# A change to a kernel

A Trainium2 kernel in Tile. Each change is traced through the code before it is run; then its result is given, and at the end why.

## The inputs

From the reference program:

~~~python
kernel_name = 'mk_adaln_d1_jaxref_r4_04c994'
~~~

The reference program's inputs, by name, type and shape:

~~~text
L0_attn_hidden_states: float32 [4, 512, 512]
L0_attn_Wq: float32 [512, 384]
L0_attn_Wk: float32 [512, 384]
L0_attn_Wv: float32 [512, 768]
L0_attn_Wa: float32 [512, 6]
L0_attn_Wb: float32 [512, 6]
L0_attn_Wg: float32 [512, 768]
L0_attn_Wo: float32 [768, 512]
L0_attn_conv_wq: float32 [384, 4]
L0_attn_conv_wk: float32 [384, 4]
L0_attn_conv_wv: float32 [768, 4]
L0_attn_A_log: float32 [6]
L0_attn_dt_bias: float32 [6]
L0_attn_norm_weight: float32 [128]
L0_ffn_w_gate: float32 [2048, 512]
L0_ffn_w_up: float32 [2048, 512]
L0_ffn_w_down: float32 [512, 2048]
L0_c: float32 [4, 512]
L0_wmod: float32 [512, 3072]
~~~

## The kernel

This version passes the check below. Lines that stand in the diff are not repeated here, as marked.

~~~python
from contextlib import ExitStack
import concourse.bass as bass
import concourse.tile as tile
from concourse import mybir
from concourse.masks import make_identity
from concourse._compat import with_exitstack
F32 = mybir.dt.float32
AF = mybir.ActivationFunctionType
ALU = mybir.AluOpType
AX = mybir.AxisListType
PSUM = bass.MemoryType.PSUM
DRAM = bass.MemoryType.DRAM
P = 128
B, T, D = 4, 512, 512
H, DK, DV = 6, 64, 128
FF = 2048
NT = T // P
C = 64
NC = T // C
S = 32
# ... lines 21 to 26 stand in the diff
FAR = -30000.0
NEVER = -3.0e38
@with_exitstack
def adaln_block(
    ctx: ExitStack,
    tc: tile.TileContext,
    x: bass.AP,
    w_q: bass.AP,
    w_k: bass.AP,
    w_v: bass.AP,
    w_ab: bass.AP,
    w_g: bass.AP,
    w_o: bass.AP,
    conv_q: bass.AP,
    conv_k: bass.AP,
    conv_v: bass.AP,
    a_log: bass.AP,
    dt_bias: bass.AP,
    norm_weight: bass.AP,
    w_gate_t: bass.AP,
    w_up_t: bass.AP,
    w_down_t: bass.AP,
    c_t: bass.AP,
    w_mod: bass.AP,
    out: bass.AP,
):
    nc = tc.nc
# ... lines 54 to 60 stand in the diff
    ident = const.tile([P, P], F32, name="ident")
    make_identity(nc, ident)
    eps = const.tile([P, 1], F32, name="eps")
# ... lines 64 to 77 stand in the diff
    pool.memset(blk[C:P, C:P], 1.0)
    upto = wpool.tile([P, P], F32, name="upto")
    pool.affine_select(
        out=upto, in_=blk, pattern=[[1, P]], compare_op=ALU.is_ge, fill=0.0, base=0,
        channel_multiplier=-1,
    )
    start = wpool.tile([P, NC, C + 1], F32, name="start")
    pool.memset(start, NEVER)
    for par in range(2):
        v = start[par * C : (par + 1) * C, par::2, 1:]
        pool.memset(v, 0.0)
        pool.affine_select(
# ... lines 90 to 96 stand in the diff
                t[lo : lo + C, :, 1, :], ident[lo : lo + C, None, lo : lo + C].broadcast_to([C, NT, C])
            )
    kpad = stat.tile([P, 2, NC, C], F32, name="kpad")
    pool.memset(kpad, 0.0)
    qpad = stat.tile([P, 2, NC + 1, C], F32, name="qpad")
    pool.memset(qpad, 0.0)
    for u in range(2):
        us = slice(u * C, (u + 1) * C)
        pool.tensor_copy(qpad[us, u, NC, :], ident[us, us])
    inv_t = [stat.tile([P, NC, 2, C], F32, name=f"inv_t{i}") for i in range(2)]
    for t in inv_t:
        pool.memset(t, 0.0)
    t11 = stat.tile([P, NC, 2, S], F32, name="t11")
    t22 = stat.tile([P, NC, 2, S], F32, name="t22")
    pool.memset(t11, 0.0)
    pool.memset(t22, 0.0)
    xs_ = stat.tile([P, NC, 2, C], F32, name="xs_")
    pool.memset(xs_, 0.0)
    for par in range(2):
        r0 = par * C + S
        pool.tensor_copy(
            xs_[r0 : r0 + S, :, par, S:], ident[r0 : r0 + S, None, r0 : r0 + S].broadcast_to([S, NC, S])
        )
    sc8 = [stat.tile([P, H, NC], F32, name=f"sc8_{i}") for i in range(2)]
    y8 = [stat.tile([P, H, NC], F32, name=f"y8_{i}") for i in range(2)]
    for i in range(2):
        pool.memset(sc8[i], 1.0)
        pool.memset(y8[i], 0.0)
    gd = [dr.tile([H, NC, C + 1], F32, name=f"gd{i}", bufs=1) for i in range(2)]
    yd = [dr.tile([H, NC, C], F32, name=f"yd{i}", bufs=1) for i in range(2)]
    far = stat.tile([H, NC, 1], F32, name="far")
    pool.memset(far, FAR)
    for t in gd:
# ... lines 130 to 136 stand in the diff
            pt = pm[:, : KD * B].rearrange("p (t b) -> p t b", b=B)
            for t in range(KD):
                for k in range(KD):
                    pe.matmul(
                        pt[:, t, :], wm[:, k, t * P : (t + 1) * P], sc_t[:, k, :],
                        start=(k == 0), stop=(k == KD - 1),
                    )
            vec.tensor_scalar_add(mod_t[:, MOD[j]], pt, 1.0 if j in (1, 4) else 0.0)
            return
        for k in range(KD):
            pe.matmul(pm[:B, :], sc_t[:, k, :], wm[:, k, :], start=(k == 0), stop=(k == KD - 1))
        val = w2.tile([P, D], F32, tag="acc", bufs=3, name=f"val{j}")[:B]
        vec.tensor_copy(val, pm[:B, :])
        mag = w2.tile([P, D], F32, tag="tmp", bufs=2, name=f"mag{j}")[:B]
        vec.scalar_tensor_tensor(mag, val, -1.0, val, ALU.mult, ALU.max)
        vec.tensor_scalar(val, val, 0.0, 2.0, ALU.is_ge, ALU.mult)
        vec.tensor_scalar_add(val, val, -1.0)
        vec.scalar_tensor_tensor(mag, mag, 0.25, val, ALU.max, ALU.mult)
        sp.dma_start(gate_d[j // 3], mag)
    modulation(1)
    modulation(0)
    def load(pool_, src, n, name, **kw):
        t = pool_.tile([P, KD, n], F32, name=name, **kw)
        sp.dma_start(t, src.rearrange("(k p) f -> p k f", p=P))
        return t
# ... lines 162 to 174 stand in the diff
        sp.dma_start(cw[nm], src.rearrange("(n p) i -> p n i", p=P))
    neg_a = wpool.tile([P, H], F32, name="neg_a")
    sp.dma_start(neg_a, a_log.partition_broadcast(P))
    act.activation(neg_a, neg_a, AF.Exp)
    pool.tensor_scalar(neg_a, neg_a, -1.0, None, ALU.mult)
    dtb = wpool.tile([P, H], F32, name="dtb")
# ... lines 181 to 219 stand in the diff
                pe.matmul(
                    pv[:, c, :], ht[:, k, c * P : (c + 1) * P], wab[:, k, :],
                    start=(k == 0), stop=(k == KD - 1),
                )
        def small(nm):
            return w2.tile([P, H, NT], F32, tag=nm, bufs=1, name=f"{nm}{b}")
        z, e, t, t2, s, beta = (small(n) for n in ("z", "e", "t", "t2", "s", "beta"))
        gy = w2.tile([P, 2, H, NT], F32, tag="gy", bufs=1, name=f"gy{b}")
        g, y = gy[:, 0], gy[:, 1]
        vec.tensor_tensor(
            z, pv[:, :, 0:H].rearrange("p c h -> p h c"),
            dtb[:, :, None].broadcast_to([P, H, NT]), ALU.add,
        )
        act.activation(beta, pv[:, :, H : 2 * H].rearrange("p c h -> p h c"), AF.Exp, scale=-1.0)
        vec.tensor_scalar_add(beta, beta, 1.0)
        vec.reciprocal(beta, beta)
        vec.scalar_tensor_tensor(e, z, -1.0, z, ALU.mult, ALU.max)
        act.activation(e, e, AF.Exp, scale=-1.0)
        vec.tensor_scalar_add(t, e, 2.0)
        vec.reciprocal(t, t)
        vec.tensor_mul(t, t, e)
        vec.tensor_mul(t2, t, t)
        vec.tensor_scalar_mul(s, t2, 1.0 / 17.0)
        for n in (15.0, 13.0, 11.0, 9.0, 7.0, 5.0, 3.0):
            vec.scalar_tensor_tensor(s, s, 1.0 / n, t2, ALU.add, ALU.mult)
        vec.scalar_tensor_tensor(s, s, 1.0, t, ALU.add, ALU.mult)
        vec.tensor_scalar_max(z, z, 0.0)
        vec.scalar_tensor_tensor(s, s, 2.0, z, ALU.mult, ALU.add)
        vec.tensor_tensor(g, s, neg_a[:, :, None].broadcast_to([P, H, NT]), ALU.mult)
# ... lines 249 to 255 stand in the diff
            for par in range(2):
                r = slice(par * C, (par + 1) * C)
                pool.tensor_scalar(dst[r, :, par::2], src[r], f, None, ALU.mult)
        pgt = ps.tile([P, 512], F32, tag="tr", bufs=1, name=f"pgt{b}")
        pe.transpose(pgt[: 2 * n, :P], gyf, ident)
        gyt = w2.tile([2 * n, P], F32, tag="gyt", bufs=1, name=f"gyt{b}")
        act.copy(gyt, pgt[: 2 * n, :P])
        sp.dma_start(
            gd[b % 2].rearrange("h (c a) i -> (h c) a i", a=2)[:, :, 1:],
            gyt[:n].rearrange("p (a i) -> p a i", a=2),
        )
        sp.dma_start(yd[b % 2].rearrange("h (c a) i -> (h c) (a i)", a=2), gyt[n:])
    def conv_silu(w, col, taps, tcol, ht, nm):
        pp = ps.tile([P, T], F32, tag="mm", name=f"pp_{nm}")
        for k in range(KD):
            pe.matmul(
                pp, w[:, k, col * P : (col + 1) * P], ht[:, k, :], start=(k == 0), stop=(k == KD - 1)
            )
        acc = w2.tile([P, T], F32, tag="acc", bufs=3, name=f"acc_{nm}")
        act.activation(acc, pp, AF.Copy, scale=taps[:, tcol, TAPS - 1 : TAPS])
        for i in range(1, TAPS):
            vec.scalar_tensor_tensor(
                acc[:, i:], pp[:, : T - i], taps[:, tcol, TAPS - 1 - i : TAPS - i], acc[:, i:],
                ALU.mult, ALU.add,
            )
        act.activation(acc, acc, AF.Silu)
        return acc
# ... lines 283 to 289 stand in the diff
        return sq
    ex, at = {}, {}
# ... lines 292 to 302 stand in the diff
                ef, ef, start.rearrange("p c i -> p (c i)"), FAR, ALU.add, ALU.max
            )
            act.activation(ef, ef, AF.Exp)
            pool.tensor_tensor(
                e[:, :, 1:], e[:, :, 1:], sc8[b % 2][:, h, :, None].broadcast_to([P, NC, C]), ALU.mult
            )
            ex[b, h] = e
        yield
        r = unit_norm(kt, 1.0, f"k{n}")
        kf = k_[:, :, 0::2, :]
        vec.tensor_mul(
            kf, kt.rearrange("p (c a i) -> p c a i", a=2, i=C), r.rearrange("p (c a i) -> p c a i", a=2, i=C)
        )
        for u in range(2):
# ... lines 317 to 328 stand in the diff
                    start=True, stop=True,
                )
            vec.tensor_tensor(
                a[:, u * NT : (u + 1) * NT].rearrange("p g a i -> p (g a) i"),
                pa.rearrange("p c (a i) -> p (c a) i", a=2), ex[b, 2 * p + u][:, :, 1:], ALU.mult,
            )
        half = H * NT * 4 // NP
        for r in range(4):
            rows = slice(r * S, (r + 1) * S)
            sp.dma_start(
                ad[b][p * half : (p + 1) * half].rearrange("(g r) j i -> r j g i", r=4)[r],
                a[rows, :, r // 2, (r % 2) * S : (r % 2 + 1) * S],
            )
# ... lines 342 to 350 stand in the diff
        yield
        for j in range(1, S - 1):
            m = S - 1 - j
            v = tmp[:, : m * j].rearrange("p (i c) -> p i c", c=j)
            vec.tensor_tensor(
                v, pm[:, j, j + 1 :, None].broadcast_to([n, m, j]),
                t[:, j : j + 1, :j].broadcast_to([n, m, j]), ALU.mult,
            )
            vec.tensor_add(t[:, j + 1 :, :j], t[:, j + 1 :, :j], v)
            if j % 5 == 0:
                yield
        vec.tensor_copy(pm, t.rearrange("p i c -> p c i"))
        td[b] = dr.tile([n, S, S], F32, tag="td", name=f"td{b}")
        ttd[b] = dr.tile([n, S, S], F32, tag="ttd", name=f"ttd{b}")
        sp.dma_start(td[b], t)
# ... lines 366 to 390 stand in the diff
            h = 2 * p + u
            for par in range(2):
                sp.dma_start(
# ... lines 394 to 400 stand in the diff
            us = slice(u * C, (u + 1) * C)
            eng = vec if u == 0 else pool
            eng.tensor_mul(
                qpad[us, u, :NC, :], qt[us].rearrange("p (c i) -> p c i", i=C),
                r[us].rearrange("p (c i) -> p c i", i=C),
            )
        yield
        vts = []
        for u in range(2):
            vts.append(conv_silu(wv, u, cw["v"], 2 * p + u, ht, f"v{n}_{u}"))
            yield
        rs = []
        for half in range(2):
            rt = w2.tile([P, 2, 2, 2, DV], F32, tag="r", bufs=3, name=f"r{n}_{half}")
            pvt = ps.tile([P, 2, 2, P], F32, tag="tr", bufs=1, name=f"pvt{n}_{half}")
            for u in range(2):
                for c in range(2):
                    cs = slice((2 * half + c) * P, (2 * half + c + 1) * P)
                    pe.transpose(pvt[:, u, c, :], vts[u][:, cs], ident)
            for par in range(2):
                rows = slice(par * C, (par + 1) * C)
                act.activation(
                    rt[rows, :, par].rearrange("p c u v -> p u c v"), pvt[rows], AF.Copy, scale=-1.0
                )
            if half == 0:
                pool.memset(rt[C:P, 0, 0], 0.0)
            rs.append(rt)
        yield
        ls, yk = {}, {}
        for u in range(2):
# ... lines 431 to 442 stand in the diff
                    l[:, :, 1:3, :], pcr[:, :, :, 0, :],
                    e[:, cs, 1:].rearrange("p (c a) i -> p c a i", a=2), ALU.mult,
                )
                vec.tensor_tensor(
                    l[:, :, 0:4:3, :], pcr[:, :, :, 1, :],
                    e[:, cs, C : C + 1].rearrange("p (c a) i -> p c a i", a=2).broadcast_to([P, 2, 2, C]),
                    ALU.mult,
                )
                y = w2.tile([P, 4, C], F32, tag="yk", bufs=4, name=f"yk{n}_{u}_{half}")
                vec.tensor_tensor(
                    y, pc[:, :, 1, :], y8[b % 2][:, h, cs, None].broadcast_to([P, 4, C]), ALU.mult
                )
                ls[u, half], yk[u, half] = l, y
            yield
        sg = w2.tile([P, 2, T], F32, tag="sg", bufs=1, name=f"sg{n}")
        for u in range(2):
            pg = ps.tile([P, T], F32, tag="mm", name=f"pg{n}_{u}")
            for k in range(KD):
                pe.matmul(
                    pg, wg[:, k, u * DV : (u + 1) * DV], ht[:, k, :], start=(k == 0), stop=(k == KD - 1)
                )
            act.activation(sg[:, u, :], pg, AF.Silu)
            yield
        it = inv_t[(NP * b + p) % 2]
        third = H * NT * 4 // NP
        tb, ttb = (
            t[b][p * third : (p + 1) * third].rearrange("(g r) i c -> r i g c", r=4) for t in (td, ttd)
        )
        for par in range(2):
            r0 = par * C
# ... lines 473 to 490 stand in the diff
                    pw[:, c], yk[u, half][:, 2 * i : 2 * i + 2, :], it[:, u * NT + c],
                    start=True, stop=True,
                )
            gs = slice(u * NT, (u + 1) * NT)
            vec.tensor_copy(it[C:P, gs, 0, :], pw[0:C, :, 0, :])
            act.copy(it[0:C, gs, 1, :], pw[C:P, :, 1, :])
        yield
        return dict(b=b, p=p, r=rs, l=ls, it=it, sg=sg)
    def scan(st, ot):
        b, p = st["b"], st["p"]
        n = f"{b}_{p}"
        rs, it = st["r"], st["it"]
        for half in range(2):
            o = w2.tile([P, 2, 2, DV], F32, tag="o", bufs=2, name=f"o{n}_{half}")
            for i in range(4):
                c = 4 * half + i
                t, par = divmod(i, 2)
# ... lines 508 to 518 stand in the diff
                        start=True, stop=True,
                    )
                if c < NC - 1:
                    nh, ni = divmod(c + 1, 4)
# ... lines 523 to 529 stand in the diff
            vec.tensor_reduce(ms, osq, AX.X, ALU.add)
            act.activation(ms, ms, AF.Sqrt, scale=1.0 / DV, bias=eps)
            vec.reciprocal(ms, ms)
            pool.tensor_tensor(of, of, ms[:, :, None].broadcast_to([P, 4, DV]), ALU.mult)
            pot = ps.tile([P, 2, 2, P], F32, tag="tr", bufs=1, name=f"pot{n}_{half}")
            for u in range(2):
                for t in range(2):
                    pe.transpose(pot[:, u, t, :], o[:, t, u, :], ident)
            hs = slice(half * 2 * P, (half + 1) * 2 * P)
            vec.scalar_tensor_tensor(
                ot[:, 2 * p : 2 * p + 2, hs], pot.rearrange("p u t v -> p u (t v)"), nw,
                st["sg"][:, :, hs], ALU.mult, ALU.mult,
# ... lines 542 to 573 stand in the diff
        if p == 0:
            outs[b] = w1.tile([P, H, T], F32, tag="ot", name=f"ot{b}")
# ... lines 576 to 662 stand in the diff
    import concourse.bacc as bacc
    from concourse.bass_utils import run_bass_kernel_spmd
    a = {k: np.asarray(v) for k, v in inputs.items()}
    laid_out = [
        ("x", a[_PRE + "hidden_states"]),
        ("w_q", a[_PRE + "Wq"]),
        ("w_k", a[_PRE + "Wk"]),
        ("w_v", a[_PRE + "Wv"]),
        ("w_ab", np.concatenate([a[_PRE + "Wa"], a[_PRE + "Wb"]], axis=1)),
        ("w_g", a[_PRE + "Wg"]),
        ("w_o", a[_PRE + "Wo"]),
        ("conv_q", a[_PRE + "conv_wq"]),
        ("conv_k", a[_PRE + "conv_wk"]),
        ("conv_v", a[_PRE + "conv_wv"]),
        ("a_log", a[_PRE + "A_log"]),
        ("dt_bias", a[_PRE + "dt_bias"]),
        ("norm_weight", a[_PRE + "norm_weight"]),
        ("w_gate_t", a["L0_ffn_w_gate"].T),
        ("w_up_t", a["L0_ffn_w_up"].T),
        ("w_down_t", a["L0_ffn_w_down"].T),
        ("c_t", a["L0_c"].T),
        ("w_mod", a["L0_wmod"]),
    ]
    nc = bacc.Bacc("TRN2", target_bir_lowering=False, num_devices=1)
    arrays, args = {}, []
    for name, v in laid_out:
        v = np.ascontiguousarray(v)
        arrays[f"in_{name}_dram"] = v
        args.append(
            nc.dram_tensor(f"in_{name}_dram", v.shape, mybir.dt.from_np(v.dtype), kind="ExternalInput").ap()
        )
    out = nc.dram_tensor("out_dram", (B, T, D), F32, kind="ExternalOutput").ap()
    with tile.TileContext(nc) as tc:
        adaln_block(tc, *args, out)
    r = run_bass_kernel_spmd(nc, [arrays], core_ids=[0])
    return r.results[0]["out_dram"]
~~~

## The check

Each version is built for the chip and then run in the instruction-level simulator with its race detector on. The run must end, and the outputs must be finite and agree with the reference within bounds. A version can fail by a data race, a semaphore race, a deadlock, NaN or inf, wrong values, a read of memory that it has not written, or a refusal by the build. The simulator fills memory that was never written with NaN and refuses most reads of bytes that still belong to an earlier tile. Tile gives a tile its slot at its first write; tiles of one tag take their slots in the order in which the code first writes them, while other ready work may be reordered; a deadlock over slots is found when the kernel is built.

## Change 1, to the kernel above

~~~diff
--- before.py
+++ after.py
@@ -21,6 +21,7 @@
 KD = D // P
 NP = H // 2
 NF = FF // P
+NQ = 4
 TAPS = 4
 EPS = 1e-5
 G_FLOOR = -1000.0
@@ -54,7 +55,6 @@
     vec, act, pool, pe, sp = nc.vector, nc.scalar, nc.gpsimd, nc.tensor, nc.sync
     const = ctx.enter_context(tc.tile_pool(name="const", bufs=1))
     dram = ctx.enter_context(tc.tile_pool(name="dram", bufs=1, space=DRAM))
-    xmid = [dram.tile([T, D], F32, name=f"xmid{b}") for b in range(B)]
     gate_d = dram.tile([2, B, D], F32, name="gate_d")
     sc_t = const.tile([P, KD, B], F32, name="sc_t")
     sp.dma_start(sc_t, c_t.rearrange("(k p) b -> p k b", p=P))
@@ -64,14 +64,13 @@
     pool.memset(eps, EPS)
     mod_t = const.tile([P, 4, KD, B], F32, name="mod_t")
     MOD = {0: 0, 1: 1, 3: 2, 4: 3}
-    attn = ExitStack()
-    wpool = attn.enter_context(tc.tile_pool(name="wpool", bufs=1))
-    stat = attn.enter_context(tc.tile_pool(name="stat", bufs=1))
-    big = attn.enter_context(tc.tile_pool(name="big", bufs=2))
-    w1 = attn.enter_context(tc.tile_pool(name="w1", bufs=1))
-    w2 = attn.enter_context(tc.tile_pool(name="w2", bufs=2))
-    dr = attn.enter_context(tc.tile_pool(name="dr", bufs=2, space=DRAM))
-    ps = attn.enter_context(tc.tile_pool(name="ps", bufs=2, space=PSUM))
+    wpool = ctx.enter_context(tc.tile_pool(name="wpool", bufs=1))
+    stat = ctx.enter_context(tc.tile_pool(name="stat", bufs=1))
+    w1 = ctx.enter_context(tc.tile_pool(name="w1", bufs=1))
+    w2 = ctx.enter_context(tc.tile_pool(name="w2", bufs=2))
+    fp = ctx.enter_context(tc.tile_pool(name="fp", bufs=2))
+    dr = ctx.enter_context(tc.tile_pool(name="dr", bufs=2, space=DRAM))
+    ps = ctx.enter_context(tc.tile_pool(name="ps", bufs=2, space=PSUM))
     blk = wpool.tile([P, P], F32, name="blk")
     pool.memset(blk, 0.0)
     pool.memset(blk[0:C, 0:C], 1.0)
@@ -90,7 +89,7 @@
             out=v, in_=v, pattern=[[0, NC // 2], [1, C]], compare_op=ALU.is_equal, fill=NEVER,
             base=0, channel_multiplier=-1,
         )
-    ki = [stat.tile([P, NT, 3, C], F32, name=f"ki{i}") for i in range(4)]
+    ki = [stat.tile([P, NT, 3, C], F32, name=f"ki{i}") for i in range(NP)]
     for t in ki:
         for lo in (0, C):
             pool.tensor_copy(
@@ -130,7 +129,7 @@
         sp.dma_start(t[:, :, 0:1], far)
     act.activation(sc_t, sc_t, AF.Silu)
     def modulation(j):
-        wm = big.tile([P, KD, D], F32, tag="big", name=f"wm{j}")
+        wm = w1.tile([P, KD, D], F32, tag=f"ht{j % 2}", name=f"wm{j}")
         sp.dma_start(wm, w_mod[:, j * D : (j + 1) * D].rearrange("(k p) f -> p k f", p=P))
         pm = ps.tile([P, 512], F32, tag="mm", name=f"pm{j}")
         if j in MOD:
@@ -162,13 +161,12 @@
     def load_x(b):
         ts = []
         for c in range(NT):
-            t = w2.tile([P, D], F32, tag="xt", bufs=4, name=f"xt{b}_{c}")
+            t = w2.tile([P, D], F32, tag="xn", bufs=4, name=f"xt{b}_{c}")
             sp.dma_start(t, x[b, c * P : (c + 1) * P, :])
             ts.append(t)
         return ts
     x0 = load_x(0)
     wab = load(wpool, w_ab, 2 * H, "wab")
-    wk = load(wpool, w_k, H * DK, "wk")
     cw = {}
     for nm, src, n in (("q", conv_q, NP), ("k", conv_k, NP), ("v", conv_v, H)):
         cw[nm] = wpool.tile([P, n, TAPS], F32, name=f"conv_{nm}")
@@ -181,39 +179,40 @@
     sp.dma_start(dtb, dt_bias.partition_broadcast(P))
     nw = wpool.tile([P, 1], F32, name="nw")
     sp.dma_start(nw, norm_weight.rearrange("(p o) -> p o", o=1))
-    wq = load(wpool, w_q, H * DK, "wq")
-    wo = wpool.tile([P, H, D], F32, name="wo")
-    sp.dma_start(wo, w_o.rearrange("(h p) f -> p h f", p=P))
-    def gate_rows(wp, which, b):
-        g = wp.tile([P, D], F32, tag="gate", bufs=1, name=f"gate{which}_{b}")
+    def gate_rows(which, b):
+        g = w1.tile([P, D], F32, tag=f"gate{which}", name=f"gate{which}_{b}")
         sp.dma_start(g, gate_d[which, b].partition_broadcast(P))
         return g
-    def normed_t(pp, wp, hp, b, which, xts, inplace):
-        ht = hp.tile([P, KD, T], F32, tag="big", name=f"ht{which}_{b}")
+    def normed_t(b, which, xts):
+        ht = w1.tile([P, KD, T], F32, tag=f"ht{which}", name=f"ht{which}_{b}")
+        xns = []
         for c in range(NT):
             xt = xts[c]
-            st = wp.tile([P, vec.BN_STATS_DIM], F32, tag="st", name=f"st{which}_{b}_{c}")
+            st = w2.tile([P, vec.BN_STATS_DIM], F32, tag="st", name=f"st{which}_{b}_{c}")
             vec.bn_stats(st, xt)
-            mv = wp.tile([P, vec.BN_AGGR_DIM], F32, tag="mv", name=f"mv{which}_{b}_{c}")
+            mv = w2.tile([P, vec.BN_AGGR_DIM], F32, tag="mv", name=f"mv{which}_{b}_{c}")
             vec.bn_aggr(mv, st)
-            rstd = wp.tile([P, 1], F32, tag="rstd", name=f"rstd{which}_{b}_{c}")
+            rstd = w2.tile([P, 1], F32, tag="rstd", name=f"rstd{which}_{b}_{c}")
             act.activation(rstd, mv[:, 1:2], AF.Sqrt, bias=eps)
             vec.reciprocal(rstd, rstd)
-            xn = xt if inplace else wp.tile([P, D], F32, tag="xn", name=f"xn{which}_{b}_{c}")
+            xn = xt
+            if which == 1:
+                xn = w2.tile([P, D], F32, tag="xn", bufs=4, name=f"xn{b}_{c}")
             vec.tensor_scalar(xn, xt, mv[:, 0:1], rstd, ALU.subtract, ALU.mult)
-            pt = pp.tile([P, KD, P], F32, tag="tr", bufs=1, name=f"pxt{which}_{b}_{c}")
-            for k in range(KD):
-                pe.transpose(pt[:, k, :], xn[:, k * P : (k + 1) * P], ident)
-            for k in range(KD):
-                act.activation(
-                    ht[:, k, c * P : (c + 1) * P], pt[:, k, :], AF.Identity,
-                    bias=mod_t[:, 2 * which, k, b : b + 1],
-                    scale=mod_t[:, 2 * which + 1, k, b : b + 1],
-                )
+            xns.append(xn)
+            yield
+        for k in range(KD):
+            pt = ps.tile([P, NT, P], F32, tag="tr", bufs=1, name=f"pxt{which}_{b}_{k}")
+            for c in range(NT):
+                pe.transpose(pt[:, c, :], xns[c][:, k * P : (k + 1) * P], ident)
+            act.activation(
+                ht[:, k, :], pt.rearrange("p c i -> p (c i)"), AF.Identity,
+                bias=mod_t[:, 2 * which, k, b : b + 1], scale=mod_t[:, 2 * which + 1, k, b : b + 1],
+            )
             yield
         return ht
     def head_scalars(b, ht):
-        pab = ps.tile([P, 512], F32, tag="prep", name=f"pab{b}")
+        pab = ps.tile([P, 512], F32, tag="mm", name=f"pab{b}")
         pv = pab[:, : NT * 2 * H].rearrange("p (c h) -> p c h", h=2 * H)
         for c in range(NT):
             for k in range(KD):
@@ -249,7 +248,7 @@
         vec.tensor_scalar_max(g, g, G_FLOOR)
         n = H * NT
         gyf = gy.rearrange("p a h c -> p (a h c)")
-        pd = ps.tile([P, 512], F32, tag="prep", name=f"pd{b}")
+        pd = ps.tile([P, 512], F32, tag="mm", name=f"pd{b}")
         pe.matmul(pd[:, :n], upto, gyf[:, :n], start=True, stop=True)
         act.activation(gyf[:, n:], pd[:, :n], AF.Exp)
         for dst, src, f in ((sc8[b % 2], beta, -1.0), (y8[b % 2], y, 1.0)):
@@ -283,7 +282,7 @@
     def unit_norm(t, scale, nm):
         sq = w2.tile([P, T], F32, tag="sq", bufs=1, name=f"sq_{nm}")
         pool.tensor_mul(sq, t, t)
-        pn = ps.tile([P, T], F32, tag="prep", name=f"pn_{nm}")
+        pn = ps.tile([P, T], F32, tag="mm", name=f"pn_{nm}")
         pe.matmul(pn, blk, sq, start=True, stop=True)
         act.activation(sq, pn, AF.Sqrt, scale=scale)
         vec.reciprocal(sq, sq)
@@ -292,11 +291,12 @@
     ad, td, ttd = {}, {}, {}
     def keys(b, p, ht):
         n = f"{b}_{p}"
-        k_ = ki[(NP * b + p) % 4]
-        kt = conv_silu(wk, p, cw["k"], p, ht, f"k{n}")
+        k_ = ki[p]
+        wk = load(w2, w_k[:, p * P : (p + 1) * P], P, f"wk{n}", tag="wkq")
+        kt = conv_silu(wk, 0, cw["k"], p, ht, f"k{n}")
         for u in range(2):
             h = 2 * p + u
-            e = w2.tile([P, NC, C + 1], F32, tag="ex", bufs=7, name=f"ex{b}_{h}")
+            e = w2.tile([P, NC, C + 1], F32, tag="ex", bufs=H, name=f"ex{b}_{h}")
             ef = e.rearrange("p c i -> p (c i)")
             sp.dma_start(ef, gd[b % 2][h].rearrange("c i -> (c i)").partition_broadcast(P))
             vec.tensor_tensor_scan(
@@ -317,12 +317,12 @@
             us = slice(u * C, (u + 1) * C)
             pool.tensor_copy(kpad[us, u].rearrange("p (c a) i -> p c a i", a=2), kf[us])
         yield
-        a = w2.tile([P, NC, 2, C], F32, tag="at", bufs=4, name=f"at{n}")
+        a = w2.tile([P, NC, 2, C], F32, tag="at", bufs=NP, name=f"at{n}")
         at[b, p] = a
         if p == 0:
             ad[b] = dr.tile([H * NT * 4, S, S], F32, tag="ad", name=f"ad{b}")
         for u in range(2):
-            pa = ps.tile([P, NT, P], F32, tag="prep", name=f"pa{n}_{u}")
+            pa = ps.tile([P, NT, P], F32, tag="mm", name=f"pa{n}_{u}")
             for c in range(NT):
                 pe.matmul(
                     pa[:, c, :], kpad[:, u, 2 * c : 2 * c + 2, :], k_[:, c, 0::2, :],
@@ -342,9 +342,9 @@
         yield
     def inverses(b):
         n = H * NT * 4
-        pm = w1.tile([n, S, S], F32, tag="pm", name=f"pm_{b}")
+        pm = w2.tile([P, S, S], F32, tag="r", bufs=3, name=f"pm_{b}")[:n]
         sp.dma_start(pm, ad[b])
-        t = w1.tile([n, S, S], F32, tag="ti", name=f"ti_{b}")
+        t = w2.tile([P, S, S], F32, tag="r", bufs=3, name=f"ti_{b}")[:n]
         tmp = w1.tile([n, S * S // 4], F32, tag="tip", name=f"tip_{b}")
         vec.tensor_copy(t, pm.rearrange("p j i -> p i j"))
         vec.memset(t.rearrange("p i j -> p (i j)")[:, :: S + 1], 1.0)
@@ -366,25 +366,20 @@
         sp.dma_start(ttd[b], pm)
         yield
     hts = {}
-    def ahead(b, part):
-        if part == 0:
-            xts = x0 if b == 0 else load_x(b)
-            hts[b] = yield from normed_t(ps, w2, big, b, 0, xts, True)
-            head_scalars(b, hts[b])
-            if b == 0:
-                for j in (2, 3, 4, 5):
-                    modulation(j)
-            yield
-            yield from keys(b, 0, hts[b])
-        elif part == 1:
-            yield from keys(b, 1, hts[b])
-            yield from keys(b, 2, hts[b])
-        else:
-            yield from inverses(b)
+    def first_part(b):
+        hts[b] = yield from normed_t(b, 0, x0 if b == 0 else load_x(b))
+        head_scalars(b, hts[b])
+        if b == 0:
+            for j in (2, 3, 4, 5):
+                modulation(j)
+        yield
+        for p in range(NP):
+            yield from keys(b, p, hts[b])
     def prepare(b, p):
         n = f"{b}_{p}"
         ht = hts[b]
-        k_ = ki[(NP * b + p) % 4]
+        k_ = ki[p]
+        wq = load(w2, w_q[:, p * P : (p + 1) * P], P, f"wq{n}", tag="wkq")
         wv = load(w2, w_v[:, p * 2 * DV : (p + 1) * 2 * DV], 2 * DV, f"wv{n}", tag="wvg", bufs=3)
         wg = load(w2, w_g[:, p * 2 * DV : (p + 1) * 2 * DV], 2 * DV, f"wg{n}", tag="wvg", bufs=3)
         for u in range(2):
@@ -394,7 +389,7 @@
                     ex[b, h][(1 - par) * C : (2 - par) * C, par::2, 1:],
                     yd[b % 2][h, par::2, :].partition_broadcast(C),
                 )
-        qt = conv_silu(wq, p, cw["q"], p, ht, f"q{n}")
+        qt = conv_silu(wq, 0, cw["q"], p, ht, f"q{n}")
         yield
         r = unit_norm(qt, float(DK), f"q{n}")
         for u in range(2):
@@ -431,12 +426,12 @@
             h = 2 * p + u
             e = ex[b, h]
             for half in range(2):
-                pc = ps.tile([P, 4, 2, C], F32, tag="prep", name=f"pc{n}_{u}_{half}")
+                pc = ps.tile([P, 4, 2, C], F32, tag="mm", name=f"pc{n}_{u}_{half}")
                 for i in range(4):
                     c = 4 * half + i
                     lhs = k_[:, c // 2, c % 2 : c % 2 + 2, :]
                     pe.matmul(pc[:, i], lhs, qpad[:, u, c : NC + 1 : NC - c, :], start=True, stop=True)
-                l = w2.tile([P, 2, 4, C], F32, tag="l", bufs=6, name=f"l{n}_{u}_{half}")
+                l = w2.tile([P, 2, 4, C], F32, tag="l", bufs=5, name=f"l{n}_{u}_{half}")
                 cs = slice(4 * half, 4 * half + 4)
                 pcr = pc.rearrange("p (c a) s i -> p c a s i", a=2)
                 vec.tensor_tensor(
@@ -473,18 +468,18 @@
             sp.dma_start(t11[r0 : r0 + S, :, par, :], tb[2 * par])
             sp.dma_start(t22[r0 + S : r0 + C, :, par, :], ttb[2 * par + 1])
             sp.dma_start(it[r0 : r0 + S, :, par, :S], ttb[2 * par])
-        px = ps.tile([P, NC, 2, S], F32, tag="prep", name=f"px{n}")
+        px = ps.tile([P, NC, 2, S], F32, tag="mm", name=f"px{n}")
         for g in range(NC):
             pe.matmul(px[:, g], at[b, p][:, g], t11[:, g], start=True, stop=True)
         act.copy(xs_[:, :, :, :S], px)
         yield
-        pxt = ps.tile([P, NC, 2, S], F32, tag="prep", name=f"pxt{n}")
+        pxt = ps.tile([P, NC, 2, S], F32, tag="mm", name=f"pxt{n}")
         for g in range(NC):
             pe.matmul(pxt[:, g], xs_[:, g], t22[:, g], start=True, stop=True)
         act.copy(it[:, :, :, S:], pxt)
         yield
         for u in range(2):
-            pw = ps.tile([P, NT, 2, C], F32, tag="prep", name=f"pw{n}_{u}")
+            pw = ps.tile([P, NT, 2, C], F32, tag="mm", name=f"pw{n}_{u}")
             for c in range(NT):
                 half, i = divmod(c, 2)
                 pe.matmul(
@@ -508,11 +503,11 @@
                 tok = slice(par * C, (par + 1) * C)
                 cha = slice((1 - par) * C, (2 - par) * C)
                 r = rs[half][:, t, par]
-                pf = ps.tile([P, 2, DV], F32, tag="seq", bufs=3, name=f"pf{n}_{c}")
+                pf = ps.tile([P, 2, DV], F32, tag="seq", bufs=2, name=f"pf{n}_{c}")
                 for u in range(2):
                     pe.matmul(pf[:, u], it[:, u * NT + c // 2], r[:, u], start=True, stop=True)
                 act.copy(r[tok], pf[tok])
-                pm = ps.tile([P, 2, DV], F32, tag="seq", bufs=3, name=f"pm{n}_{c}")
+                pm = ps.tile([P, 2, DV], F32, tag="seq", bufs=2, name=f"pm{n}_{c}")
                 for u in range(2):
                     pe.matmul(
                         pm[:, u], st["l"][u, half][:, t, 2 * par : 2 * par + 2, :], r[:, u],
@@ -523,7 +518,7 @@
                     vec.tensor_copy(rs[nh][tok, ni // 2, ni % 2], pm[tok])
                 act.copy(o[tok, t], pm[cha])
                 yield
-            osq = w2.tile([P, 4, DV], F32, tag="osq", bufs=1, name=f"osq{n}_{half}")
+            osq = w2.tile([P, 4, DV], F32, tag="sq", bufs=1, name=f"osq{n}_{half}")
             of = o.rearrange("p t u v -> p (t u) v")
             pool.tensor_mul(osq, of, of)
             ms = w2.tile([P, 4], F32, tag="ms", name=f"ms{n}_{half}")
@@ -542,32 +537,95 @@
             )
             yield
     def project(b, ot):
-        ga = gate_rows(w2, 0, b)
+        ga = gate_rows(0, b)
+        wos = []
+        for p in range(NP):
+            t = w2.tile([P, 2, D], F32, tag="wvg", bufs=3, name=f"wo{b}_{p}")
+            sp.dma_start(t, w_o[p * 2 * DV : (p + 1) * 2 * DV, :].rearrange("(h p) f -> p h f", p=P))
+            wos.append(t)
+        mids[b] = []
         for c in range(NT):
-            xr = w2.tile([P, D], F32, tag="xt", bufs=4, name=f"xr{b}_{c}")
-            sp.dma_start(xr, x[b, c * P : (c + 1) * P, :])
+            xm = fp.tile([P, D], F32, tag="xm", bufs=5, name=f"xm{b}_{c}")
+            sp.dma_start(xm, x[b, c * P : (c + 1) * P, :])
             pw = ps.tile([P, D], F32, tag="mm", name=f"pwo{b}_{c}")
             for h in range(H):
                 pe.matmul(
-                    pw, ot[:, h, c * P : (c + 1) * P], wo[:, h, :], start=(h == 0), stop=(h == H - 1)
+                    pw, ot[:, h, c * P : (c + 1) * P], wos[h // 2][:, h % 2, :],
+                    start=(h == 0), stop=(h == H - 1),
                 )
             tmp = w2.tile([P, D], F32, tag="tmp", bufs=2, name=f"tmpa{b}_{c}")
             vec.tensor_mul(tmp, pw, ga)
-            pool.tensor_add(tmp, tmp, xr)
-            sp.dma_start(xmid[b][c * P : (c + 1) * P, :], tmp)
-            yield
+            pool.tensor_add(xm, xm, tmp)
+            mids[b].append(xm)
+            yield
+    def feed_forward(b):
+        xm = mids[b]
+        ht = yield from normed_t(b, 1, xm)
+        gb = gate_rows(1, b)
+        hids, wdn = {}, {}
+        def down(q):
+            for c in range(NT):
+                pd = ps.tile([P, D], F32, tag="ffn", bufs=3, name=f"pd{b}_{q}_{c}")
+                for i in range(NQ):
+                    pe.matmul(
+                        pd, hids[q, i][:, c * P : (c + 1) * P], wdn[q, i // 2][:, i % 2, :],
+                        start=(i == 0), stop=(i == NQ - 1),
+                    )
+                tmp = w2.tile([P, D], F32, tag="tmp", bufs=2, name=f"tmpf{b}_{q}_{c}")
+                vec.tensor_mul(tmp, pd, gb)
+                pool.tensor_add(xm[c], xm[c], tmp)
+                if q == NF // NQ - 1:
+                    sp.dma_start(out[b, c * P : (c + 1) * P, :], xm[c])
+                yield
+        for i in range(NF):
+            q, j = divmod(i, NQ)
+            cs = slice(i * P, (i + 1) * P)
+            w = fp.tile([P, 2, KD, P], F32, tag="fw", bufs=4, name=f"wgu{b}_{i}")
+            for a, src in enumerate((w_gate_t, w_up_t)):
+                sp.dma_start(w[:, a], src[:, cs].rearrange("(k p) f -> p k f", p=P))
+            if j % 2 == 0:
+                wd = fp.tile([P, 2, D], F32, tag="fw", bufs=4, name=f"wdn{b}_{i}")
+                sp.dma_start(
+                    wd, w_down_t[i * P : (i + 2) * P, :].rearrange("(j p) d -> p j d", p=P)
+                )
+                wdn[q, j // 2] = wd
+            pgu = []
+            for a in range(2):
+                pj = ps.tile([P, T], F32, tag="ffn", bufs=3, name=f"pgu{b}_{i}_{a}")
+                for k in range(KD):
+                    pe.matmul(pj, w[:, a, k, :], ht[:, k, :], start=(k == 0), stop=(k == KD - 1))
+                pgu.append(pj)
+            hid = fp.tile([P, T], F32, tag="hid", bufs=6, name=f"hid{b}_{i}")
+            act.activation(hid, pgu[0], AF.Silu)
+            vec.tensor_mul(hid, hid, pgu[1])
+            hids[q, j] = hid
+            yield
+            if j == 0 and q > 0:
+                yield from down(q - 1)
+        yield from down(NF // NQ - 1)
+    mids = {}
+    def stepped(gens):
+        got = [None] * len(gens)
+        left = dict(enumerate(gens))
+        while left:
+            for i, gen in list(left.items()):
+                try:
+                    next(gen)
+                except StopIteration as e:
+                    got[i] = e.value
+                    del left[i]
+                    continue
+                yield
+        return got
     def together(gens, steps):
-        got = [None] * len(gens)
         left = dict(enumerate(gens))
         while left:
             for i, gen in list(left.items()):
                 try:
                     for _ in range(steps[i]):
                         next(gen)
-                except StopIteration as e:
-                    got[i] = e.value
+                except StopIteration:
                     del left[i]
-        return got
     outs = {}
     def second_half(st):
         b, p = st["b"], st["p"]
@@ -576,87 +634,23 @@
         yield from scan(st, outs[b])
         if p == NP - 1:
             yield from project(b, outs[b])
-    def chain(*gens):
-        for g in gens:
-            yield from g
-    together([chain(*(ahead(0, i) for i in range(3)))], (1,))
-    ready = together([prepare(0, 0)], (1,))[0]
-    for i in range(B * NP):
-        b, p = divmod(i, NP)
-        gens, steps = [second_half(ready)], [1]
-        if i + 1 < B * NP:
-            gens.append(prepare(*divmod(i + 1, NP)))
+    def attention(b):
+        yield from first_part(b)
+        ready = yield from stepped([inverses(b), prepare(b, 0)])
+        for p in range(NP):
+            gens = [second_half(ready[-1])]
+            if p + 1 < NP:
+                gens.append(prepare(b, p + 1))
+            ready = yield from stepped(gens)
+    for b in range(B + 1):
+        gens, steps = [], []
+        if b < B:
+            gens.append(attention(b))
+            steps.append(3)
+        if b > 0:
+            gens.append(feed_forward(b - 1))
             steps.append(1)
-        if b + 1 < B:
-            gens.append(ahead(b + 1, p))
-            steps.append(1)
-        if p == NP - 1:
-            together(gens[2:], (1,))
-            gens, steps = gens[:2], steps[:2]
-        got = together(gens, steps)
-        ready = got[1] if len(got) > 1 else None
-    attn.close()
-    def load_ffn(pool_, i):
-        cs = slice(i * P, (i + 1) * P)
-        tiles = []
-        for nm, src in (("wgt", w_gate_t), ("wup", w_up_t)):
-            t = pool_.tile([P, KD, P], F32, name=f"{nm}{i}")
-            sp.dma_start(t, src[:, cs].rearrange("(k p) f -> p k f", p=P))
-            tiles.append(t)
-        t = pool_.tile([P, D], F32, name=f"wdn{i}")
-        sp.dma_start(t, w_down_t[cs, :])
-        return [*tiles, t]
-    with ExitStack() as ffn:
-        fw = ffn.enter_context(tc.tile_pool(name="fw", bufs=1))
-        fh = ffn.enter_context(tc.tile_pool(name="fh", bufs=2))
-        f2 = ffn.enter_context(tc.tile_pool(name="f2", bufs=2))
-        pf_ = ffn.enter_context(tc.tile_pool(name="pf", bufs=3, space=PSUM))
-        def load_mid(b):
-            ts = []
-            for c in range(NT):
-                t = f2.tile([P, D], F32, tag="xt", bufs=8, name=f"xm{b}_{c}")
-                sp.dma_start(t, xmid[b][c * P : (c + 1) * P, :])
-                ts.append(t)
-            return ts
-        xm = load_mid(0)
-        weights = [load_ffn(fw, i) for i in range(NF)]
-        for b in range(B):
-            if b > 0:
-                xm = load_mid(b)
-            ht = together([normed_t(pf_, f2, fh, b, 1, xm, False)], (1,))[0]
-            gb = gate_rows(f2, 1, b)
-            acc = [
-                pf_.tile([P, D], F32, tag=f"acc{c}", bufs=1, name=f"pacc{b}_{c}") for c in range(NT)
-            ]
-            def down(i, hid):
-                for c in range(NT):
-                    pe.matmul(
-                        acc[c], hid[:, c * P : (c + 1) * P], weights[i][2],
-                        start=(i == 0), stop=(i == NF - 1),
-                    )
-            last = None
-            for i in range(NF):
-                pgu = []
-                for j in range(2):
-                    pj = pf_.tile([P, T], F32, tag="mm", name=f"pgu{b}_{i}_{j}")
-                    for k in range(KD):
-                        pe.matmul(
-                            pj, weights[i][j][:, k, :], ht[:, k, :],
-                            start=(k == 0), stop=(k == KD - 1),
-                        )
-                    pgu.append(pj)
-                if last is not None:
-                    down(i - 1, last)
-                hid = f2.tile([P, T], F32, tag="hid", bufs=3, name=f"hid{b}_{i}")
-                act.activation(hid, pgu[0], AF.Silu)
-                vec.tensor_mul(hid, hid, pgu[1])
-                last = hid
-            down(NF - 1, last)
-            for c in range(NT):
-                y = f2.tile([P, D], F32, tag="y", bufs=3, name=f"y{b}_{c}")
-                vec.tensor_mul(y, acc[c], gb)
-                pool.tensor_add(y, y, xm[c])
-                sp.dma_start(out[b, c * P : (c + 1) * P, :], y)
+        together(gens, steps)
 _PRE = "L0_attn_"
 def kernel(**inputs):
     import numpy as np
~~~

### Trace

1. Hunks in order.
 - `NQ = 4` is new.
 - `xmid` leaves DRAM. The pools `big`, `fw`, `fh`, `f2` and `pf` go, `fp` comes, and all pools stay open to the end.
 - `ki` goes from 4 tiles to `NP` = 3.
 - `wm` moves to w1 tags `ht0`/`ht1`.
 - `xt` becomes w2 tag `xn`, bufs=4. `wk`, `wq` and `wo` are streamed through `wkq` and `wvg`.
 - `normed_t` collects four `xns`, then writes one `tr` tile per k.
 - PSUM `prep` merges into `mm`; `seq` goes 3 to 2; `ffn` is new with 3.
 - `ex` goes 7 to 6, `at` 4 to 3, `l` 6 to 5. `pm_`/`ti_` share tag `r`; `osq` shares `sq`.
 - `project` writes `xm` tiles (bufs=5). `feed_forward` reads and updates them, and shares tags `xn`, `st`, `mv`, `rstd`, `tmp` and `tr` with attention.
 - The driver runs three steps of `attention(b)` to one of `feed_forward(b - 1)`.

2. PSUM: mm 2 + tr 1 + seq 2 + ffn 3 = 8 banks, exactly the eight 2 KiB banks the Trainium skill gives in its PSUM page. Every tile is at most 2048 bytes. It fits.

3. SBUF bytes per partition, each tile rounded to 32.
 - const: 512+32+64+256 = 864.
 - wpool: 512+512+2080+192+64+64+96+32+32+32 = 3616.
 - stat: ki 9216, kpad 4096, qpad 4608, inv_t 8192, t11/t22 4096, xs_ 4096, sc8/y8 768, far 32 = 35104.
 - w1: ht 16384, gates 4096, tip 1024, ot 12288 = 33792.
 - w2: xn 8192, acc 6144, tmp 4096, six small 576, gy 192, gyt 512, sq 2048, ex 12480, at 12288, r 12288, wkq 4096, wvg 12288, l 10240, yk 4096, sg 4096, o 4096, and st/mv/rstd/ms 256 = 97984.
 - fp: xm 10240, fw 16384, hid 12288 = 38912.
 - Total 210272, against about 208 KiB (the Trainium skill's SBUF page: 224 less 16 for descriptors). It fits by about 2,500 bytes.

4. Are the sharing shapes equal? `r`: [P,2,2,2,128] is 4096 bytes, and [P,32,32] is 4096. `wo` [P,2,512] matches `wv` [P,4,256]. `wd` [P,2,512] matches `w` [P,2,4,128]. `[:n]` gives the 96 rows that `ad` has. Closed.

5. Tag `fw`, 4 slots, order w0, wd0, w1, w2, wd2, w3, w4, wd4, then `down(0)`. At wd4 the live tiles are wd0, wd2, w4, wd4: four. Would a fixed rotation put w3 on wd0? Slots come from a free pool. In the passing code, wm2 to wm5 run through two `big` slots while ht0 holds one, which a rotation would jam. So w3 takes the slot of w0 or w1. Closed.

6. `hid`, 6 slots: four of group q plus one of q+1 before `down(q)`, so five live. Closed.

7. Tag `r`, 3 slots: pm_ and ti_ take two, rt half 0 the third. rt half 1 waits for `inverses`, which reads nothing made by `prepare`. Closed.

8. Tag `l`, 5 slots: the old scan holds four. By c=3 its two half-0 tiles are free, so three new ones fit. The fourth waits for c=7 of the old scan. Scan uses `seq`, `r`, old `l`, `it` and `o`, and c=4..7 need no `mm` tile, so they can proceed while `pc` waits. Closed.

9. Tag `xn`: `load_x(b)` takes all four slots; f0 of `feed_forward(b - 1)` comes fifth and waits with its `mv` and `rstd` held. The order in `mv` is a0, a1, a2, f0, a3, f1. f0 holds one of two slots and a3 takes the other. The k steps of attention then need no `mv`, and their `tr` tiles precede those of feed_forward. The xt tiles are released after k=3. Closed.

10. Tag `xm`, 5 slots. Four are written in `project(b)` and stay live through `pool.tensor_add(xm[c], xm[c], tmp)` and the output DMA of `down(3)` in `feed_forward(b)`. The `project(b+1)` tiles come from the same tag. Is `down(3)` traced before them? Steps need counting.
 - Attention: normed_t 8, scalars 1, keys 3×3 = 9, so 18. `inverses` yields 1+6+1 = 8 and `prepare` 12 (q, norm, v 2, r, l 2, sg 2, px, pxt, pw), so 20. p=0: scan 10 + prepare 12 = 22; p=1: 22; p=2: scan 10 + project 4 = 14. Total 96.
 - Feed forward: normed 8; i=0..3 steps 9 to 12; i=4 step 13; down(0) 14 to 17; i=5..8 steps 18 to 21; down(1) 22 to 25; i=9..12 steps 26 to 29; down(2) 30 to 33; i=13..15 steps 34 to 36; down(3) 37 to 40.
 - At 3:1, project's steps 93 to 96 fall in rounds 31 and 32. Down(3) begins in round 37, about 15 attention steps later. So all of `project(b+1)` is traced first.

11. With b=0: xm0_0..3 hold four slots and xm1_0 takes the fifth. `sp.dma_start(xm, x[...])` for xm1_1 waits for a release of some xm0_c, hence for a `down(3)` addition of `feed_forward(0)`. Waiting alone is harmless, because down(3) could be scheduled ahead. Does down(3) need something held by project(1)?

12. It needs tag `tmp`, bufs=2, shared by `tmpa{b}_{c}` and `tmpf{b}_{q}_{c}`. The order of first writes is: tmpa1_0, (tmpf0_2_1), tmpa1_1, tmpa1_2, tmpa1_3, tmpf0_2_2, tmpf0_2_3, tmpf0_3_0 and on. tmpa1_0 is released, since xm1_0 has its slot. tmpa1_1 is written by `vec.tensor_mul(tmp, pw, ga)`, but its last reader `pool.tensor_add(xm, xm, tmp)` needs xm1_1. tmpa1_2 likewise needs xm1_2, which comes after xm1_1 in its tag. Both `tmp` slots are held.
 tmpa1_3 cannot be placed, so neither can tmpf0_2_2 nor tmpf0_3_0. No xm0_c is released until a tmpf0_3_c exists. The chain is xm1_1 → xm0_c released → tmpf0_3_c → `tmp` slot → tmpa1_1 read → xm1_1: a cycle.

13. Can reordering escape? It would have to write tmpf0_3_0 before tmpa1_2, against the order within the tag. Holding tmpa1_1 back does not help, since tmpf0_3_0 comes after it in any case. The five `xm` slots give only one spare. The cycle holds on every schedule.

14. Remaining places: `wvg` holds three `wo` tiles with no prepare alive in that stretch; `ki[p]` is reused in order for the next batch, after its reads. The `osq`/`sq` tiles live within one step. `ex` has six for six heads. None of these comes sooner.

15. Ranking: the slot cycle over `xm` and `tmp` between `project(1)` and `down(3)` of `feed_forward(0)` is certain. Space and banks fit, and no wrong read appeared. The forecast is a slot deadlock, found while building.

Verdict before the run: it deadlocks (chance of passing: 4 in 100).

### Result

The version deadlocked.

~~~text
DeadlockException: Deadlock detected!
Tile wm2_332 (needed by I-333, InstDMACopy from kernel.py::133) is waiting for a slot of tag 'ht0' of pool 'w1' (bufs=1); all of that tag's slots are held by ht0_0_215.
Tile wm5_387 (needed by I-388, InstDMACopy from kernel.py::133) is waiting for a slot of tag 'ht1' of pool 'w1' (bufs=1); all of that tag's slots are held by wm3_347.
Tile wk0_2_501 (needed by I-502, InstDMACopy from kernel.py::159) is waiting for a slot of tag 'wkq' of pool 'w2' (bufs=2); all of that tag's slots are held by wk0_0_402, wk0_1_452.
Tile wg0_1_797 (needed by I-798, InstDMACopy from kernel.py::159) is waiting for a slot of tag 'wvg' of pool 'w2' (bufs=3); all of that tag's slots are held by wg0_0_560, wv0_0_558, wv0_1_795.
Tile wdn0_2_2010 (needed by I-2011, InstDMACopy from kernel.py::588) is waiting for a slot of tag 'fw' of pool 'fp' (bufs=4); all of that tag's slots are held by wdn0_0_1894, wgu0_0_1891, wgu0_1_1956, wgu0_2_2007.
Tile xm1_1_2968 (needed by I-2969, InstDMACopy from kernel.py::549) is waiting for a slot of tag 'xm' of pool 'fp' (bufs=5); all of that tag's slots are held by xm0_0_1410, xm0_1_1422, xm0_2_1434, xm0_3_1446, xm1_0_2948.
If the tiles on a line above must be live at the same time, raise bufs= for their tag or give some of them another tag.
  line 689, in kernel: with tile.TileContext(nc) as tc:
~~~

## Trying a fix

The message has wm2_332 waiting for the single 'ht0' slot, held by ht0_0_215. `first_part(0)` writes ht0 in `normed_t`, then calls `modulation(2)`. Moving `wm` from `big` to `tag=f"ht{j % 2}"` set this off: ht0_0 is read through `prepare(0, 2)`, yet pm2 precedes every later 'mm' tile, so those readers wait on wm2. wk0_2 waits behind them; wm5 waits on wm3, whose pm3 follows pm2. A repair must run modulations 2 to 5 before `normed_t`, since the spare of about 2,500 bytes cannot hold another 8192-byte tile. The xm1_1 line is also the cycle of steps 11 and 12, independent of this one: tmpa needs slots apart from tmpf. Tag 'acc' has three, of equal size, and feed_forward never uses it.

~~~diff
--- before.py
+++ after.py
@@ -368,9 +368,9 @@
     hts = {}
     def first_part(b):
-        hts[b] = yield from normed_t(b, 0, x0 if b == 0 else load_x(b))
-        head_scalars(b, hts[b])
         if b == 0:
             for j in (2, 3, 4, 5):
                 modulation(j)
+        hts[b] = yield from normed_t(b, 0, x0 if b == 0 else load_x(b))
+        head_scalars(b, hts[b])
         yield
         for p in range(NP):
@@ -554,5 +554,5 @@
                     start=(h == 0), stop=(h == H - 1),
                 )
-            tmp = w2.tile([P, D], F32, tag="tmp", bufs=2, name=f"tmpa{b}_{c}")
+            tmp = w2.tile([P, D], F32, tag="acc", bufs=3, name=f"tmpa{b}_{c}")
             vec.tensor_mul(tmp, pw, ga)
             pool.tensor_add(xm, xm, tmp)
~~~

All six `wm` tiles now come and go before ht0_0 and ht1_0 need their slots. While xm1_1 waits, tmpa1_1 to tmpa1_3 can fill 'acc' without stopping tmpf0_3_c, so down(3) releases the xm0 tiles. No tile grows, and the space total stays 210272. The remaining risk is an order cycle in 'tr', 'mv' or 'l' that the first jam hid, or a value fault that no run has reached; the recount of those tags found none. Chance of passing: 84 in 100.

The patched version passed the check.

The run confirms that with both hunks the build ends and the values agree; it was not run on a chip. The patch cures the fault for the check, but neither hunk was tested alone. "must run modulations 2 to 5 before `normed_t`" is false: `ht1` stands free until `feed_forward(0)` and could serve them. "The xm1_1 line is also the cycle" is unproven: that line names no `tmp`.

## Why change 1 failed

The rule that decides is the checker's: first writes within a tag keep the code's order, so a blocked PSUM tile stops every later one of its tag. Before the change `big` had bufs=2: the long-lived `ht` tile kept one slot while the `wm` tiles took turns in the other. The second hunk rests on the same rule, applied to `tmp`; no run shows that second cycle.

On a chip. The build stops while the instructions are being ordered, so no program exists and nothing reaches a chip.

The trace in hindsight. Deadlock came, but by a cause the trace missed. Step 12 decided it with the `xm`/`tmp` cycle, which recounts correctly from step 10 (96 attention steps, 40 feed-forward, `down(3)` from round 37). It is a likely second fault that no run isolates: the build stalls earlier, and a load of x issued ahead would wait for an `xm` slot anyway. The patched version takes `tmpa` out of `tmp`, so its pass does not test that cycle.

Step 14 is false as a closing: its "Remaining places" leave out the tags `ht0` and `ht1`, where the wait comes sooner than the `xm`/`tmp` cycle. Step 5 named "wm2 to wm5" but never carried them to the new tags, which step 1 had listed. The space sum (210272) and eight banks recount. The pass bears out, for the patched version, that steps 2 and 3 fit and that the closings of steps 5 to 9 hold.

To carry over. When tiles move to a tag whose slots a long-lived tile can fill, follow each later tile of that tag: if its consumer makes the first write of a tile of another tag, and the readers that would free the slot need later tiles of that other tag, the order of first writes closes a cycle.
